# A change to a kernel

A Trainium2 kernel in Tile. Each change is traced through the code before it is run; then its result is given, and at the end why.

## The inputs

The reference program's inputs, by name, type and shape:

~~~text
x: float32 [32, 128, 128]
cond_1024: float32 [32, 128]
L0_cond_weight: float32 [128, 128]
L0_attn_W_qkv: float32 [128, 3072]
L0_attn_W_out: float32 [1024, 128]
L0_cond2_W_f: float32 [128, 128]
L0_cond2_b_f: float32 [128]
L0_cond2_W_i: float32 [128, 128]
L0_cond2_b_i: float32 [128]
L0_cond2_W_h: float32 [128, 128]
L0_cond2_b_h: float32 [128]
L0_ffn_cn_w1: float32 [128, 128]
L0_ffn_cn_b1: float32 [128]
L0_ffn_cn_w2: float32 [128, 64]
L0_ffn_cn_b2: float32 [64]
L0_ffn_cn_w3: float32 [64, 32]
L0_ffn_cn_b3: float32 [32]
L0_ffn_cn_w4: float32 [32, 1]
L0_ffn_cn_b4: float32 [1]
L0_ffn_gc_w1: float32 [128, 64]
L0_ffn_gc_b1: float32 [64]
L0_ffn_gc_w2: float32 [64, 32]
L0_ffn_gc_b2: float32 [32]
L0_ffn_gc_w3: float32 [32, 1]
L0_ffn_gc_b3: float32 [1]
L0_ffn_adaptive_range: float32 [1]
L1_cond_gate_w: float32 [384, 4]
L1_cond_gate_b: float32 [4]
L1_cond_time_w: float32 [128, 8]
L1_cond_time_b: float32 [8]
L1_cond_ew1: float32 [4, 128, 512]
L1_cond_eb1: float32 [4, 512]
L1_cond_ew2: float32 [4, 512, 128]
L1_cond_eb2: float32 [4, 128]
L1_cond_sw1: float32 [128, 512]
L1_cond_sb1: float32 [512]
L1_cond_sw2: float32 [512, 128]
L1_cond_sb2: float32 [128]
L1_attn_Wq: float32 [128, 128]
L1_attn_bq: float32 [128]
L1_attn_Wk: float32 [128, 128]
L1_attn_bk: float32 [128]
L1_attn_Wv: float32 [128, 128]
L1_attn_bv: float32 [128]
L1_attn_gamma: float32 [128]
L1_attn_beta: float32 [128]
L1_cond2_base_layer: float32 [128, 128]
L1_cond2_w1: float32 [128, 128]
L1_cond2_b1: float32 [128]
L1_cond2_w2: float32 [128, 2048]
L1_cond2_b2: float32 [2048]
L1_cond2_ln_g: float32 [128]
L1_cond2_ln_b: float32 [128]
L1_ffn_slot_init: float32 [64, 128]
L1_ffn_w1: float32 [256, 64]
L1_ffn_b1: float32 [64]
L1_ffn_w2: float32 [64, 64]
L1_ffn_b2: float32 [64]
L1_ffn_tau: float32 [1]
L1_ffn_Wih: float32 [384, 128]
L1_ffn_Whh: float32 [384, 128]
L1_ffn_bih: float32 [384]
L1_ffn_bhh: float32 [384]
L1_ffn_wq: float32 [128, 32]
L1_ffn_bq: float32 [32]
L1_ffn_wk: float32 [128, 32]
L1_ffn_bk: float32 [32]
L1_ffn_wv: float32 [128, 128]
L1_ffn_bv: float32 [128]
L1_ffn_ln_g: float32 [128]
L1_ffn_ln_b: float32 [128]
L1_ffn_wvp: float32 [128, 128]
L1_ffn_bvp: float32 [128]
L1_ffn_wo: float32 [128, 128]
L1_ffn_bo: float32 [128]
~~~

## The kernel

This version passes the check below. Parts that the changes do not touch are left out, as marked.

~~~python
import math
from contextlib import ExitStack
import numpy as np
import concourse.bacc as bacc
import concourse.bass as bass
import concourse.tile as tile
from concourse import mybir
from concourse.bass_utils import run_bass_kernel_spmd
F32 = mybir.dt.float32
BF16 = mybir.dt.bfloat16
U32 = mybir.dt.uint32
I32 = mybir.dt.int32
AF = mybir.ActivationFunctionType
ALU = mybir.AluOpType
AX = mybir.AxisListType
P = 128
B = 32
S = 128
D = 128
NT = B * S
CB = 4
CH = CB * S
NCH = NT // CH
NEG = -1e30
IMM = -3.0e38
LH = S // 3
def _rows(a):
    a = np.asarray(a)
    out = np.zeros((P, a.shape[1]), np.float32)
    out[: a.shape[0]] = a
    return out
def _col(v):
    v = np.asarray(v)
    return v.reshape(v.shape[0], 1)
def _rep(v, n=P):
    v = np.asarray(v).reshape(1, -1)
    return np.broadcast_to(v, (n, v.shape[1]))
def _const_causal():
    q, k = np.arange(P)[:, None], np.arange(P)[None, :]
    return np.where(k <= q, 0.0, NEG).astype(np.float32)
def _const_twist():
    t = np.zeros((P, P), np.float32)
    for j in range(P):
        t[(j + 64) % P, j] = 1.0 if j < 32 or j >= 96 else -1.0
    return t
def _const_headmask():
    p, j = np.arange(P)[:, None] % 32 // 8, np.arange(4)[None, :]
    return np.where(p == j, 1.0 / math.sqrt(8.0), 0.0).astype(np.float32)
def _const_rankmask():
    p, j = np.arange(P)[:, None] // 8 % 4, np.arange(4)[None, :]
    return (p == j).astype(np.float32)
def _const_reset():
    r = np.ones((P, CH), np.float32)
    r[:, ::S] = 0.0
    return r
def _const_before():
    e, j = np.arange(4)[:, None], np.arange(4)[None, :]
    return np.broadcast_to((j < e).astype(np.float32).reshape(1, 16), (2 * CB, 16))
EW = 512 + 512 + 4 + 1 + S
# ... lines 60 to 72 left out
def _packs(i):
# ... lines 74 to 78 left out
    base = [
# ... lines 80 to 92 left out
        ("cn_b2", _col(np.tile(n0("cn_b2"), 2))),
        ("cn_b3", _col(np.tile(n0("cn_b3"), 2))),
# ... lines 95 to 109 left out
        ("f_b1", _col(np.tile(f("b1"), 2))),
# ... lines 111 to 127 left out
    mix = [
        ("w_f", g("L0_cond2_W_f").T),
        ("w_i", g("L0_cond2_W_i").T),
        ("w_h", g("L0_cond2_W_h").T),
        ("reset", _const_reset()),
        ("cn_w1", n0("cn_w1")),
        ("cn_w2", n0("cn_w2")),
        ("cn_w3", np.tile(n0("cn_w3"), (2, 1))),
        ("cn_w4", np.tile(np.broadcast_to(n0("cn_w4"), (32, P)), (2, 1))),
        ("gc_w1", n0("gc_w1")),
        ("gc_w2", n0("gc_w2")),
        ("gc_w3", np.broadcast_to(n0("gc_w3"), (32, P))),
        ("twist", _const_twist()),
    ]
    moe = [
        ("gate_w", c("gate_w").reshape(3, P, 4).transpose(1, 0, 2).reshape(P, 12)),
        ("time_w", c("time_w")),
        ("gate_b", _rep(c("gate_b"), 2 * CB)),
        ("time_b", _rep(c("time_b"), 2 * CB)),
        ("before", _const_before()),
        ("experts", _rep(np.arange(4, dtype=np.float32), 2 * CB)),
        ("row0", 4.0 * np.arange(P, dtype=np.float32)[:, None]),
        ("sw1", c("sw1")),
        ("sw2", c("sw2").reshape(4, P, D).transpose(1, 0, 2).reshape(P, 4 * D)),
    ]
    attn1 = [
        ("wq", g("L1_attn_Wq")),
        ("wk", g("L1_attn_Wk")),
        ("wv", np.concatenate([g("L1_attn_Wv"), np.ones((P, 1), np.float32)], axis=1)),
        ("bv", _rep(g("L1_attn_bv"))),
        ("a_base", g("L1_cond2_base_layer")),
    ]
    lowr = [
        ("a_w1", g("L1_cond2_w1")),
        ("a_w2", g("L1_cond2_w2").reshape(P, 2, P, 8).transpose(0, 1, 3, 2).reshape(P, 16 * P)),
    ]
    ffn = [
        ("f_w1a", f("w1")[:D]),
        ("f_w1b", np.tile(f("w1")[D:], (1, 2))),
        ("f_w2", np.tile(f("w2"), (2, 1))),
        ("f_slotT", f("slot_init").T),
        ("f_wih", f("Wih").T),
        ("f_whh", f("Whh").T),
        ("f_wq", f("wq")),
        ("f_wk", f("wk")),
        ("f_wv", f("wv")),
        ("f_wvpT", f("wvp").T),
        ("f_wo", f("wo")),
        ("f_b2", _rep(f("b2"))),
        ("f_bv", _rep(f("bv"))),
        ("f_bo", _rep(f("bo"))),
    ]
    expert = [("expert", _expert_rows(c))]
    return {"expert": expert, "base": base, "attn0": attn0, "attn0o": attn0o, "mix": mix, "moe": moe, "attn1": attn1, "ffn": ffn, "lowr": lowr}
class Staggered:
    def __init__(self, *lags):
        self.lags, self.items, self.t = lags, [], 0
    def push(self, *stages):
        self.items.append(stages)
        self._step()
    def older(self, *stages):
        self.items.append(stages)
        self._stages(range(1, len(self.lags)))
    def newest(self):
        self._stages(range(1))
        self.t += 1
    def _stages(self, ks):
        for k in ks:
            n = self.t - self.lags[k]
            if 0 <= n < len(self.items) and k < len(self.items[n]) and self.items[n][k]:
                self.items[n][k]()
    def _step(self):
        self._stages(range(len(self.lags)))
        self.t += 1
    def flush(self):
        for _ in range(max(self.lags)):
            self._step()
def program(ctx, tc, out, xT, packs, where):
    nc = tc.nc
    pinned = []
    class Pinned:
        def __init__(self, engine, pinned):
            self.engine, self.pinned = engine, pinned
        def __getattr__(self, name):
            f = getattr(self.engine, name)
            def call(*args, **kwargs):
                ins = f(*args, **kwargs)
                return tc.keep_in_program_order(ins) if self.pinned else ins
            return call
    pinned_g = []
    V, T, G, A = Pinned(nc.vector, pinned), Pinned(nc.tensor, pinned), Pinned(nc.gpsimd, pinned_g), nc.scalar
    wpool = ctx.enter_context(tc.tile_pool(name="weights", bufs=1))
    psum = ctx.enter_context(tc.tile_pool(name="psum", bufs=1, space=bass.MemoryType.PSUM))
    small = ctx.enter_context(tc.tile_pool(name="small", bufs=1))
    loaded = {}
    def load(name, pool, eng):
        ap = packs[name]
        t = pool.tile([P, ap.shape[1]], F32, tag="w_" + name, name="w_" + name, bufs=1)
        n = ap.shape[1]
        step = 2048
        for c0 in range(0, n, step):
            c1 = min(n, c0 + step)
            eng.dma_start(t[:, c0:c1], ap[:, c0:c1])
        loaded[name] = t
    def w(name):
        pack, rows, c0, n = where[name]
        return loaded[pack][:rows, c0 : c0 + n]
    RING = "AABBBCCC"
    turn = {"all": 0, "scores": 0}
    short = []
    def bank(tag):
        return psum.tile([P, 512], F32, tag="ps" + tag, name="ps", bufs=RING.count(tag))
    def ps():
        if short:
            return bank("C")
        turn["all"] += 1
        return bank(RING[(turn["all"] - 1) % 8])
    def ps_scores():
        turn["scores"] += 1
        return bank(RING[(turn["scores"] - 1) % 5])
    def mm(out_, lhsT, rhs, start=True, stop=True):
        T.matmul(out_, lhsT=lhsT, rhs=rhs, start=start, stop=stop)
    def inner(ap, n):
        return ap.unsqueeze(2).to_broadcast([ap.shape[0], ap.shape[1], n])
    def outer(ap, n):
        return ap.unsqueeze(1).to_broadcast([ap.shape[0], n, ap.shape[1]])
    def tt(eng, out_, a, b, op):
        eng.tensor_tensor(out_, a, b, op)
    X = wpool.tile([P, NT], F32, tag="X", name="X")
    load("base", wpool, nc.sync)
    for g in range(NCH):
        (nc.sync if g % 2 else nc.scalar).dma_start(X[:, bass.ts(g, CH)], xT[:, bass.ts(g, CH)])
    def col(g):
        return X[:, bass.ts(g, CH)]
    def b3(ap):
        return ap.rearrange("p (b s) -> p b s", s=S)
    def halves(ap):
        return ap.rearrange("p (u t) -> p u t", u=2)
# ... lines 266 to 269 left out
    def stile(shape, name):
        return small.tile(shape, F32, tag=name, name=name)
    def rstd_of(var, shape, name, eps):
        t = stile(shape, name)
        V.tensor_scalar(t, var, eps, None, ALU.add)
        A.activation(t, t, AF.Sqrt)
        V.reciprocal(t, t)
        return t
    ysT = stile([P, B], "ysT")
    V.tensor_scalar(ysT, condT, float(1.0 / np.sqrt(np.float32(D))), None, ALU.mult)
    ys2 = stile([P, B], "ys2")
    tt(V, ys2, ysT, ysT, ALU.mult)
    cw2 = stile([P, D], "cw2")
    tt(V, cw2, w("cond_w"), w("cond_w"), ALU.mult)
    p_d = ps()
    mm(p_d[:, :B], cw2, ys2)
    dT = rstd_of(p_d[:, :B], [P, B], "dT", 1e-8)
    cst = stile([B, 6], "cst")
    V.bn_stats(cst, w("cond"))
    cmv = stile([B, 2], "cmv")
    V.bn_aggr(cmv, cst)
    crs = rstd_of(cmv[:, 1:2], [B, 1], "crs", 1e-5)
    ae = stile([B, D], "ae")
    V.tensor_scalar(ae, w("cond"), cmv[:, 0:1], crs, ALU.subtract, ALU.mult)
    aeT = stile([P, B], "aeT")
    p_ae = ps()
    T.transpose(p_ae[:, :B], ae, ident[:B, :B])
    V.tensor_scalar(aeT, p_ae[:, :B], w("a_ln_g"), w("a_ln_b"), ALU.mult, ALU.add)
    def act(*args, **kwargs):
        return tc.keep_in_program_order(A.activation(*args, **kwargs))
    silu_c = stile([P, B], "silu_c")
    mpool = ctx.enter_context(tc.tile_pool(name="mixs", bufs=2))
    left, right = ExitStack(), ExitStack()
    apool = left.enter_context(tc.tile_pool(name="a0", bufs=2))
    tpool = ctx.enter_context(tc.tile_pool(name="t2", bufs=2, side="right"))
    qpool = right.enter_context(tc.tile_pool(name="a0q", bufs=2, side="right"))
    load("attn0", qpool, nc.gpsimd)
    load("attn0o", apool, nc.gpsimd)
    load("mix", wpool, nc.sync)
    load("moe", wpool, nc.sync)
    load("attn1", wpool, nc.sync)
    load("ffn", wpool, nc.sync)
    load("lowr", qpool, nc.sync)
    w_qkv, w_out = w("w_qkv"), w("w_out")
    twice16 = wpool.tile([P, 2, P], BF16, tag="twice16", name="twice16")
    for u in range(2):
        V.tensor_copy(halves(twice16[:, u, :]), outer(ident[:, bass.ts(u, 64)], 2))
    bars16 = wpool.tile([P, P], BF16, tag="bars16", name="bars16")
    V.tensor_scalar(bars16, ident, NEG, None, ALU.mult)
    causal16 = qpool.tile([P, 3, 64], BF16, tag="causal16", name="causal16", bufs=1)
    V.memset(causal16[:, 0], 0.0)
    V.tensor_copy(causal16[:, 1:3], outer(causal[:, 0:64], 2))
    zeros = wpool.tile([P, S], F32, tag="zeros", name="zeros")
    G.memset(zeros, 0.0)
    def const(name, src, scale):
        t = stile([P, 1], name)
        V.tensor_scalar(t, src, scale, None, ALU.mult)
        return t
    hb3 = const("hb3", w("gc_b3"), 0.5)
    hb4 = const("hb4", w("cn_b4"), 0.5)
    ar7 = const("ar7", w("arange"), 0.7)
    ar3 = const("ar3", w("arange"), 0.3)
    hTs, qks, vs, oTs = {}, {}, {}, {}
    def modulated(g):
        bs = slice(g * CB, (g + 1) * CB)
        xs = qpool.tile([P, CH], F32, tag="xs", name="xs", bufs=1)
        tt(G, b3(xs), b3(col(g)), inner(ysT[:, bs], S), ALU.mult)
        p = ps()
        mm(p, w("cond_w"), xs)
        hTs[g] = qpool.tile([P, CH], F32, tag="hT", name="hT")
        tt(V, b3(hTs[g]), b3(p), inner(dT[:, bs], S), ALU.mult)
    def projections(h):
        g, u = h // 2, h % 2
        qks[h], vs[h] = {}, {}
        def qk(i):
            c0 = (4 * u + i // 2) * P + (i % 2) * 1024
            p = ps()
            mm(p, w_qkv[:, c0 : c0 + P], hTs[g])
            t = qpool.tile([P, CH], F32, tag="qk", name="qk", bufs=16)
            act(t, p, AF.Copy, scale=1.0 if i % 2 else 0.125)
            qks[h][i] = t
        def vv(b):
            c0 = 2048 + u * 512
            p = ps()
            mm(p, hTs[g][:, bass.ts(b, S)], w_qkv[:, c0 : c0 + 512])
            t = apool.tile([P, 8, 64], F32, tag="v", name="v", bufs=8)
            act(t, p.rearrange("p (h d) -> p h d", d=64), AF.Copy)
            o = apool.tile([P, 4, 64], F32, tag="vo", name="vo", bufs=8)
            nc.sync.dma_start(o[64:P], t[0:64, 4:8])
            vs[h][b] = t, o
        return [lambda i=i: qk(i) for i in range(8)] + [lambda b=b: vv(b) for b in range(4)]
    def unit(h, b):
        g = h // 2
        cs = bass.ts(b, S)
        q2 = slice(b * S, b * S + 64), slice(b * S + 64, b * S + S)
        at = {}
        if b == 0:
            oTs[h] = apool.tile([P, 4, CH], F32, tag="oT", name="oT")
        def scores():
            two = [ps()[:, 0 : 3 * S].rearrange("p (c k) -> p c k", k=192) for par in range(2)]
            for par in range(2):
                mm(two[par], twice16[:, 0, :], outer(causal16.rearrange("p u k -> p (u k)"), 2), stop=False)
            for late in (1, 0):
                for slot in range(2):
                    for k in range(4):
                        par, side = k % 2, (k // 2 + k) % 2
                        r = slice(64 * par, 64 * par + 64)
                        i = 2 * slot + side
                        o = two[par][64 * side : 64 * side + 64, slot, slice(0, S) if late else slice(S, 192)]
                        mm(o, qks[h][2 * i][r, q2[late]], qks[h][2 * i + 1][r, cs if late else q2[0]], start=False, stop=not late and slot == 1)
            s = apool.tile([P, 6, S], F32, tag="s_sb", name="s_sb", bufs=5)
            m6 = apool.tile([P, 2, 2, 3], F32, tag="s_max6", name="s_max6", bufs=5)
            nm = apool.tile([P, 2, 2], F32, tag="s_max", name="s_max", bufs=5)
            for par in range(2):
                V.tensor_reduce(m6[:, par], two[par].rearrange("p c (n k) -> p c n k", k=64), AX.X, ALU.max, negate=True)
                tt(V, nm[:, par], m6[:, par, :, 0], m6[:, par, :, 1], ALU.min)
                tt(V, s[:, 4:6, bass.ts(par, 64)], two[par][:, :, S:192], inner(m6[:, par, :, 2], 64), ALU.add)
                for slot in range(2):
                    act(s[:, 2 * par + slot], two[par][:, slot, 0:S], AF.Exp, bias=nm[:, par, slot : slot + 1])
            act(s[:, 4:6], s[:, 4:6], AF.Exp)
            sm = apool.tile([P, 8], F32, tag="s_sum", name="s_sum", bufs=5)
            late, early = s[:, 0:4], s[:, 4:6].rearrange("p c (n k) -> p (c n) k", k=64)
            if h == 2 * NCH - 1 and b >= CB - 2:
                V.tensor_reduce(sm[:, 0:4], late, AX.X, ALU.add)
                V.tensor_reduce(sm[:, 4:8], early, AX.X, ALU.add)
                V.reciprocal(sm, sm)
                tt(V, late, late, inner(sm[:, 0:4], S), ALU.mult)
                tt(G, early, early, inner(sm[:, 4:8], 64), ALU.mult)
            else:
                half = apool.tile([P, 4, 64], F32, tag="s_half", name="s_half")
                tt(G, half, late[:, :, 0:64], late[:, :, 64:128], ALU.add)
                part = apool.tile([P, 8, 32], F32, tag="s_part", name="s_part")
                tt(G, part[:, 0:4], half[:, :, 0:32], half[:, :, 32:64], ALU.add)
                tt(G, part[:, 4:8], early[:, :, 0:32], early[:, :, 32:64], ALU.add)
                V.tensor_reduce(sm, part, AX.X, ALU.add)
                V.reciprocal(sm, sm)
                tt(G, late, late, inner(sm[:, 0:4], S), ALU.mult)
                tt(G, early, early, inner(sm[:, 4:8], 64), ALU.mult)
            at["s"] = s
        def turned():
            pT = apool.tile([P, 6, S], F32, tag="pT", name="pT", bufs=3)
            p = ps()
            for i in range(4):
                T.transpose(p[:, bass.ts(i, S)], at["s"][:, i, :], ident)
            act(pT[:, 0:4], b3(p), AF.Copy)
            p = ps()
            for i in range(2):
                T.transpose(p[:, bass.ts(i, S)], at["s"][:, 4 + i, :], ident)
            V.tensor_copy(pT[:, 4:6], b3(p)[:, 0:2])
            at["pT"] = pT
        def values():
            p = ps()
            (v, vo), pT = vs[h][b], at["pT"]
            for late in (1, 0):
                for i in range(4):
                    slot, side = i // 2, i % 2
                    for par in range(2):
                        o = p[64 * par : 64 * par + 64, i * S + 64 * late : i * S + 64 * late + 64]
                        r = slice(0, P) if late else slice(64 * par, 64 * par + 64)
                        vh = v[r, 4 * par + i, :] if late or not par else vo[r, i, :]
                        mm(o, vh, pT[r, 2 * par + slot if late else 4 + slot, bass.ts(side, 64)])
            V.tensor_copy(oTs[h][:, :, cs], b3(p))
        def projected():
            u = h % 2
            p = ps()
            for m in range(4):
                mm(p, w_out[:, bass.ts(4 * u + m, D)], oTs[h][:, m, :], start=(m == 0), stop=(m == 3))
            tt(V, col(g), col(g), p, ALU.add)
        return [scores, turned, values] + ([projected] if b == CB - 1 else [])
    Fs = {}
    def recurrence(g, three):
        bs = slice(g * CB, (g + 1) * CB)
        F = mpool.tile([P, CH], F32, tag="F", name="F", bufs=3)
        I, C, R = three
        for name, t in (("f", F), ("i", I)):
            p = ps()
            mm(p, w("w_" + name), col(g))
            act(t, p, AF.Sigmoid, bias=w("b_" + name))
        if g == 0:
            act(silu_c, condT, AF.Sigmoid)
            tt(G, silu_c, silu_c, condT, ALU.mult)
        p = ps()
        mm(p, w("w_h"), col(g))
        act(C, p, AF.Identity, bias=w("b_h"))
        yield
        V.scalar_tensor_tensor(R, F, 1e-8, I, ALU.add, ALU.add)
        for k in range(2):
            V.reciprocal(R[:, bass.ts(k, CH // 2)], R[:, bass.ts(k, CH // 2)])
        yield
        tt(V, F, F, R, ALU.mult)
        tt(G, I, I, R, ALU.mult)
        tt(G, I, I, C, ALU.mult)
        V.tensor_scalar(F, F, 1e-8, None, ALU.add)
        yield
        for b in range(CB):
            cs = bass.ts(b, S)
            V.tensor_tensor_scan(C[:, cs], F[:, cs], zeros, condT[:, g * CB + b : g * CB + b + 1], ALU.mult, ALU.add)
            V.tensor_tensor_scan(
                b3(R)[:, b, ::-1], b3(F)[:, b, ::-1], zeros, 1.0, ALU.mult, ALU.add
            )
        tt(G, I, I, R, ALU.mult)
        yield
        V.tensor_tensor_scan(F, w("reset"), I, 0.0, ALU.mult, ALU.add)
        tt(V, F, F, C, ALU.add)
        Fs[g] = F
    def twisted(g0, cyc, turned):
# ... lines 476 to 478 left out
        at = {}
        def first():
            at["h1"] = []
            for g in gs:
                p = ps()
                mm(p, w("cn_w1"), Fs[g])
                h1 = mpool.tile([P, CH], F32, tag="h1", name="h1")
                act(h1, p, AF.Gelu, bias=w("cn_b1"))
                at["h1"].append(h1)
            if cyc == 0:
                gct = mpool.tile([P, nb], F32, tag="gct", name="gct")
                for k, g in enumerate(gs):
                    V.tensor_reduce(gct[:, k * CB : (k + 1) * CB], b3(Fs[g]), AX.X, ALU.add)
                V.tensor_scalar(gct, gct, 1.0 / S, None, ALU.mult)
                p = ps()
                mm(p[:64, :nb], w("gc_w1"), gct)
                at["g1"] = mpool.tile([64, nb], F32, tag="g1", name="g1")
                act(at["g1"], p[:64, :nb], AF.Gelu, bias=w("gc_b1"))
        def second():
            p = ps()
            for k in range(2):
                mm(p[64 * k : 64 * k + 64], w("cn_w2"), at["h1"][k])
            at["h2"] = mpool.tile([P, CH], F32, tag="h2", name="h2", bufs=1)
            act(at["h2"], p, AF.Gelu, bias=w("cn_b2"))
            if cyc == 0:
                p = ps()
                mm(p[:32, :nb], w("gc_w2"), at["g1"])
                at["g2"] = mpool.tile([32, nb], F32, tag="g2", name="g2")
                act(at["g2"], p[:32, :nb], AF.Gelu, bias=w("gc_b2"))
        def third():
# ... lines 509 to 512 left out
            at["h3"] = mpool.tile([64, CH], F32, tag="h3", name="h3", bufs=1)
            act(at["h3"], p[:64], AF.Gelu, bias=w("cn_b3"))
            if cyc == 0:
                p = ps()
                mm(p[:, :nb], w("gc_w3"), at["g2"])
                tg = mpool.tile([P, nb], F32, tag="tg", name="tg")
                act(tg, p[:, :nb], AF.Tanh, bias=hb3, scale=0.5)
                cBs[g0] = mpool.tile([P, nb], F32, tag="cB", name="cB")
                V.tensor_scalar(cBs[g0], tg, ar7, 0.1, ALU.mult, ALU.add)
        def fourth():
# ... lines 523 to 527 left out
            for k, g in enumerate(gs):
                th = mpool.tile([P, CH], F32, tag="th", name="th")
                act(th, two[k], AF.Tanh, bias=hb4, scale=0.5)
                at["th"].append(th)
            at["TF"] = turned
            if cyc == 0:
# ... lines 534 to 536 left out
        def coupled():
            for k, g in enumerate(gs):
                th = at["th"][k]
                cB = cBs[g0][:, k * CB : (k + 1) * CB]
                V.scalar_tensor_tensor(b3(th), b3(th), ar3, inner(cB, S), ALU.mult, ALU.add)
                F, TF = Fs[g], at["TF"][k]
                if cyc < 2:
                    v = mpool.tile([P, CH], F32, tag="h1", name="v")
                    tt(G, v, th, F, ALU.mult)
                tt(V, th, th, TF, ALU.mult)
                tt(G if k else V, F, F, th, ALU.add)
                if cyc < 2:
                    tt(V if cyc == 0 else G, turned[k], TF, v, ALU.subtract)
                if cyc == 2:
                    tt(G, col(g), col(g), Fs[g], ALU.add)
# ... lines 552 to 554 left out
    def routed(g0):
        nb = 2 * CB
        bs = slice(g0 * CB, g0 * CB + nb)
        def rt(shape, name, dt=F32):
            return mpool.tile(shape, dt, tag="r_" + name, name="r_" + name, bufs=1)
# ... lines 560 to 617 left out
        rows = small.tile([P, 2, nb], U32, tag=f"rows{g0}", name="rows")
# ... lines 619 to 622 left out
    def prepared():
        p = ps()
        mm(p[:, :B], w("a_w1"), aeT)
        ah = stile([P, B], "ah")
        act(ah, p[:, :B], AF.Gelu, bias=w("a_b1"))
        p = ps()
        for k in range(16):
            mm(p[:, bass.ts(k, B)], w("a_w2")[:, bass.ts(k, P)], ah)
        xab = mpool.tile([P, CH], F32, tag="h1", name="xab").rearrange("p (k b r) -> p k b r", k=2, r=8)
        for k in range(2):
            tt(
                V,
                xab[:, k].rearrange("p b r -> p r b"),
                p[:, bass.ts(k, 256)].rearrange("p (r b) -> p r b", b=B),
                inner(w("a_b2")[:, 8 * k : 8 * k + 8], B),
                ALU.add,
            )
        p = ps()
        for i in range(2):
            for k in range(2):
                T.transpose(
                    p[:, bass.ts(2 * i + k, P)], xab[:, i, 16 * k : 16 * k + 16, :].rearrange("p b r -> p (b r)"), ident
                )
        V.tensor_copy(xabT, p.rearrange("p (i k d) -> p i k d", k=2, d=P))
        smean = stile([P, 1], "smean")
        V.tensor_reduce(smean, w("f_slotT"), AX.X, ALU.add)
        V.tensor_scalar(smean, smean, 1.0 / NS, None, ALU.mult)
        p = ps()
        mm(p[:, 0:1], w("f_w1b"), smean)
        tt(V, cb1, p[:, 0:1], w("f_b1"), ALU.add)
        V.tensor_scalar(itau, w("f_tau"), -1.0, None, ALU.mult)
        tt(V, itau, itau, w("f_tau"), ALU.max)
        V.tensor_scalar(itau, itau, 0.1, None, ALU.add)
        V.reciprocal(itau, itau)
        V.tensor_scalar(b2t, w("f_b2"), itau, None, ALU.mult)
        tt(V, bg, w("f_bih"), w("f_bhh"), ALU.add)
        p = ps()
        for k in range(3):
            mm(p[:, bass.ts(k, NS)], w("f_whh")[:, bass.ts(k, P)], w("f_slotT"))
        for k in range(2):
            V.tensor_scalar(gh[:, k], p[:, bass.ts(k, NS)], bg[:, k : k + 1], None, ALU.add)
        V.tensor_scalar(ghn, p[:, 2 * NS : 3 * NS], w("f_bhh")[:, 2:3], 0.5, ALU.add, ALU.mult)
        p = ps()
        mm(p[:, :P], w("f_wvpT"), w("f_wo"))
        V.tensor_copy(wvo, p[:, :P])
        bx = stile([P, P], "cw2")
        V.tensor_scalar(bx, ones, w("f_bvp"), None, ALU.mult)
        p = ps()
        mm(p[:, :P], bx, w("f_wo"))
        tt(V, bvo, p[:, :P], w("f_bo"), ALU.add)
    NS = 64
    xabT = stile([P, 2, 2, P], "xabT")
    cb1 = stile([P, 1], "cb1")
    itau = stile([P, 1], "itau")
    b2t = stile([P, NS], "b2t")
    bg = stile([P, 3], "bg")
    gh = stile([P, 2, NS], "gh")
    ghn = stile([P, NS], "ghn")
    wvo = stile([P, P], "wvo")
    bvo = stile([P, P], "bvo")
    cBs = {}
    NH = 2 * NCH
    modulated(0)
    for piece in projections(0):
        piece()
    pipe = Staggered(0, 3, 4, 5)
    turned = {}
    running = []
    for h in range(NH):
        pieces = projections(h + 1) if h + 1 < NH else []
        for b in range(CB):
            k = h - 6
            cycle = b == 2 and 0 <= k < NH - 7 and k % 4 < 3
            work = []
            if cycle:
                if k % 4 == 0:
                    turned = [tpool.tile([P, CH], F32, tag="t2", name="tw") for _ in range(2)]
                work = twisted(2 * (k // 4), k % 4, turned)
                work[0]()
            (pipe.older if cycle else pipe.push)(*unit(h, b))
            for gen in list(running):
                if next(gen, gen) is gen:
                    running.remove(gen)
            if b == 1 and h >= 3 and h % 2 == 1:
                gen = recurrence((h - 3) // 2, [apool.tile([P, CH], F32, tag="rec%d" % i, name="rec", bufs=1) for i in range(3)])
                next(gen)
                running.append(gen)
            if b == 0 and h % 2 == 0 and h + 2 < NH:
                modulated(h // 2 + 1)
            if h == NH - 1 and b == 2:
                pinned_g.append(True)
            if cycle and h == NH - 2:
                prepared()
            if b == 3 and k >= 0 and k % 4 == 2:
                running.append(routed(2 * (k // 4)))
            for i in range(3):
                if pieces:
                    pieces[3 * b + i]()
                if work:
                    work[i + 1]()
            if work:
                pinned.append(True)
                pipe.newest()
                work[4]()
                pinned.pop()
    right.close()
    xpool = ctx.enter_context(tc.tile_pool(name="l1x", bufs=1, side="right", reuse_waits="tile"))
    pool = None
    hmask = w("hmask")
    V1 = []
    def rest_opened():
        nonlocal pool
        left.close()
        pool = ctx.enter_context(tc.tile_pool(name="l1", bufs=1, reuse_waits="tile"))
        for i in range(2):
            v = pool.tile([P, 2 * CB, 8, 32], F32, tag=f"v{i}", name="v1")
            G.memset(v[:, :, :, 8:32], 0.0)
            G.memset(v[:, :, :, 8:9], 1.0)
            V1.append((v, pool.tile([P, CB, 8, 32], F32, tag=f"vo{i}", name="v1o")))
    XMs, Rs, MVs, prep = {}, {}, {}, {}
    known = set()
    short.append(True)
    def experts(g):
        xm = XMs[g] = xpool.tile([P, CH], F32, tag="xm", name="xm", bufs=3)
        rows, wB = picks[g - g % 2]
        at = {}
        def fetch(i):
            b, r = i // 2, i % 2
            k = g % 2 * CB + b
            ew = at["ew", i] = xpool.tile([P, EW], F32, tag="ew", name="ew", bufs=5)
            G.indirect_dma_start(ew, None, table, bass.IndirectOffsetOnAxis(ap=rows[:, r, k : k + 1], axis=0))
        def shared_in(k):
            p = bank("B")
            mm(p, w("sw1")[:, bass.ts(k, P)], col(g))
            hid = at["hid", k] = xpool.tile([P, CH], F32, tag="he", name="hid", bufs=5)
            act(hid, p, AF.Gelu_apprx_tanh, bias=w("sb1")[:, k : k + 1])
        def shared_out(k):
            hid = at["hid", k]
            if k == 0:
                at["p"] = bank("A")
            mm(at["p"], w("sw2")[:, bass.ts(k, D)], hid, start=(k == 0), stop=(k == 3))
            if k == 3:
                act(xm, at["p"], AF.Identity, bias=w("sb2"))
        def chosen_in(i):
            if ("ew", i) not in at:
                fetch(i)
            ew = at["ew", i]
            p = bank("B")
            for j in range(4):
                mm(p[:, bass.ts(j, S)], ew[:, bass.ts(j, P)], col(g)[:, bass.ts(i // 2, S)])
            he = at["he", i] = xpool.tile([P, 4, S], F32, tag="he", name="he", bufs=5)
            for j in range(4):
                act(he[:, j, :], p[:, bass.ts(j, S)], AF.Gelu_apprx_tanh, bias=ew[:, 1024 + j : 1025 + j])
        def chosen_out(i):
            b, r = i // 2, i % 2
            k = g % 2 * CB + b
            cs = bass.ts(b, S)
            if i % 4 == 0:
                at["y"] = bank("A")
            y = at["y"][:, bass.ts(i % 4, S)]
            ew, he = at["ew", i], at["he", i]
            for j in range(4):
                mm(y, ew[:, 512 + j * P : 512 + (j + 1) * P], he[:, j, :], start=(j == 0), stop=(j == 3))
            t = xpool.tile([P, S], F32, tag="ye", name="ye", bufs=3)
            V.scalar_tensor_tensor(t, y, ew[:, 1028:1029], ew[:, 1029:EW], ALU.add, ALU.mult)
            V.scalar_tensor_tensor(xm[:, cs], t, wB[:, r, k : k + 1], xm[:, cs], ALU.mult, ALU.add)
# ... lines 789 to 791 left out
    def attention_inputs(g):
        xm = XMs[g]
        vf = mpool.tile([P, CB, D], F32, tag="h3", name="vf", bufs=1)
        qm = pool.tile([P, CB], F32, tag="qm", name="qm", bufs=2)
# ... lines 796 to 802 left out
        mask16 = pool.tile([P, CB, S], BF16, tag="mask16", name="mask16", bufs=2)
# ... lines 804 to 806 left out
        qT = pool.tile([P, CH], F32, tag="qT", name="qT", bufs=2)
        pk = ps()
        mm(pk, w("wk"), xm)
        kT = pool.tile([P, CH], F32, tag="kT", name="kT", bufs=2)
# ... lines 811 to 813 left out
        MVs[g] = pool.tile([P, CB, 2], F32, tag="mv", name="mv", bufs=2)
# ... lines 815 to 817 left out
        for b in range(CB):
            mm(p[:, bass.ts(b, S)], mask16[:, b, :], bars16)
        tt(V, mask16, b3(p), outer(causal, CB), ALU.add)
        yield
        p = ps()
        for b in range(CB):
            T.transpose(p[:, bass.ts(b, S)], xm[:, bass.ts(b, S)], ident)
        R = Rs[g] = pool.tile([P, CB, D], F32, tag="R", name="R", bufs=2)
        act(R, b3(p), AF.Copy)
        yield
        v, vo = V1[g % 2]
# ... lines 829 to 831 left out
    def attention(g, b):
# ... lines 833 to 835 left out
        at = {}
        def masks(hg):
            if hg == 0:
                at["km"] = pool.tile([P, 4, S], F32, tag="km", name="km")
                tt(G, at["km"], outer(kT[:, cs], 4), inner(hmask, S), ALU.mult)
                at["p"] = []
            p = ps_scores()
            mm(p[:, 0 : 2 * S], twice16[:, 1, :], outer(mask16[:, b], 2), stop=False)
            mm(p[:, 2 * S : 3 * S], twice16[:, 0, :], outer(mask16[:, b, 0:64], 2), start=False, stop=False)
            at["p"].append(p)
        def scores():
            for late in (1, 0):
                for hg in range(4):
                    r = slice(32 * hg, 32 * hg + 32)
                    for side in range(2):
                        p = at["p"][hg][64 * side : 64 * side + 64, 0 : 2 * S] if late else at["p"][hg][64 * side : 64 * side + 64, 2 * S : 3 * S]
                        keys = at["km"][r, 2 * side : 2 * side + 2, : S if late else 64]
                        mm(p, qT[r, q2[late]], keys, start=False, stop=not late)
        def highest(hg):
            if hg == 0:
                at["m6"] = pool.tile([P, 4, 6], F32, tag="s1m6", name="s1m6", bufs=2)
                at["nm"] = pool.tile([P, 4, 2], F32, tag="s1max", name="s1max", bufs=2)
            p = at["p"][hg][:, 0 : 3 * S].rearrange("p (c k) -> p c k", k=64)
            V.tensor_reduce(at["m6"][:, hg, :], p, AX.X, ALU.max, negate=True)
            if hg % 2:
                c = slice(hg - 1, hg + 1)
                tt(V, at["nm"][:, c], at["m6"][:, c, 0:4:2], at["m6"][:, c, 1:4:2], ALU.min)
        def weights(hg):
            if hg == 0:
                at["s"] = pool.tile([P, 12, S], F32, tag="s1", name="s1", bufs=2)
            for u in range(2):
                act(at["s"][:, 2 * hg + u, :], at["p"][hg][:, bass.ts(u, S)], AF.Exp, bias=at["nm"][:, hg, u : u + 1])
        def early(hg):
            p = at["p"][hg][:, 2 * S : 3 * S]
            tt(V, halves(at["s"][:, 8 + hg, :]), halves(p), inner(at["m6"][:, hg, 4:6], 64), ALU.add)
        def early_weights():
            if "e" not in at:
                act(at["s"][:, 8:12], at["s"][:, 8:12], AF.Exp)
            at["e"] = True
        def turned(c):
            p = at["t", c] = ps()
            for j in range(4):
                T.transpose(p[:, bass.ts(j, S)], at["s"][:, 4 * c + j, :], ident)
        def kept(c):
            if "pT" not in at:
                at["pT"] = pool.tile([P, 12, S], F32, tag="p1T", name="p1T", bufs=2)
            p = at["t", c]
            act(at["pT"][:, bass.ts(c, 4)], b3(p), AF.Copy)
        def values():
            p = at["v"] = ps()
            (v, vo), pT = V1[g % 2], at["pT"]
            for late in (1, 0):
                for hg in range(4):
                    for j in range(4):
                        side, u = j // 2, j % 2
                        o = p[32 * j : 32 * j + 32, hg * S + 64 * late : hg * S + 64 * late + 64]
                        r = slice(0, P) if late else slice(64 * u, 64 * u + 64)
                        k = 2 * hg + u if late else 8 + hg
                        vh = v[r, 2 * b + u, 2 * hg + side, :] if late or not u else vo[r, b, 2 * hg + side, :]
                        mm(o, vh, pT[r, k, 64 * side : 64 * side + 64])
        def valued():
            oS = mpool.tile([P, 4, S], F32, tag="th", name="oS")
            act(oS, b3(at["v"]), AF.Copy)
            at["o"] = oS
        def back():
            p = at["n"] = ps()
            for hg in range(4):
                T.transpose(p[:, bass.ts(hg, P)], at["o"][:, hg, :], ident)
        def sums():
            r = at["r"] = pool.tile([P, 16], F32, tag="rsum1", name="rsum1", bufs=2)
            V.reciprocal(r, at["n"].rearrange("p (h d) -> p h d", d=32)[:, :, 8])
        def normed():
            po = at["n"].rearrange("p (h d) -> p h d", d=32)
            o = pool.tile([P, 16, 8], F32, tag="o1", name="o1", bufs=2)
            V.scalar_tensor_tensor(o, po[:, :, 0:8], qm[:, b : b + 1], inner(at["r"], 8), ALU.mult, ALU.mult)
            Rb = Rs[g][:, b, :]
            tt(G, Rb, Rb, o.rearrange("p h d -> p (h d)"), ALU.add)
# ... lines 913 to 917 left out
    def moments(g, b):
        if (g, b) not in known:
            st = pool.tile([P, 6], F32, tag="st", name="st", bufs=2)
            V.bn_stats(st, Rs[g][:, b, :])
            V.bn_aggr(MVs[g][:, b, :], st)
        known.add((g, b))
    def root_of(var, name, eps):
        shape = [P, var.shape[1]]
        v, y, t = (pool.tile(shape, F32, tag=name + k, name=name, bufs=2) for k in "vyt")
        V.tensor_scalar(v, var, eps, None, ALU.add)
        V.tensor_scalar(t.bitcast(I32), v.bitcast(I32), 1, None, ALU.arith_shift_right)
        V.tensor_scalar(y.bitcast(I32), t.bitcast(I32), -1.0, float(0x5F3759DF), ALU.mult, ALU.add)
        for _ in range(3):
            tt(V, t, y, y, ALU.mult)
            V.scalar_tensor_tensor(t, t, -0.5, v, ALU.mult, ALU.mult)
            V.scalar_tensor_tensor(y, t, 1.5, y, ALU.add, ALU.mult)
        return y
    XCs, XNs, HSs, ALs, SIs, RZs, SNs, TKs, Ys, ATs = ({} for _ in range(10))
    W4 = CB * NS
    def s4(ap):
        return ap.rearrange("p (b s) -> p b s", s=NS)
    LWs = {}
    def layer_made(r):
        k, e = r // 2, slice(64 * (r % 2), 64 * (r % 2) + 64)
        rb = mpool.tile([P, CB, S], F32, tag="h3", name="rb", bufs=1)
        tt(G, rb[e], outer(xabT[e, 1, k, :], CB), inner(w("umask")[e], S), ALU.mult)
        yield
        two = [ps(), ps()]
        for i in range(2):
            e = slice(64 * (r % 2) + 32 * i, 64 * (r % 2) + 32 * i + 32)
            mm(two[i], xabT[e, 0, k, :], rb[e].rearrange("p b s -> p (b s)"))
        for i in range(2):
            lw = LWs[2 * r + i] = mpool.tile([P, CB, D], F32, tag="h1", name="lw")
            tt(V, lw, b3(two[i]), outer(w("a_base"), CB), ALU.add)
    def after_attention(g, alone=False):
        R, mv = Rs[g], MVs[g]
# ... lines 954 to 956 left out
        nm = pool.tile([P, CB], F32, tag="nmr", name="nmr", bufs=2)
# ... lines 958 to 970 left out
        xc = XCs[g] = mpool.tile([P, CH], F32, tag="F", name="xc", bufs=3)
# ... lines 972 to 980 left out
        xn = XNs[g] = pool.tile([P, CB, D + 1], F32, tag="xn", name="xn", bufs=2)
        G.memset(xn[:, :, D : D + 1], 1.0)
        p = ps()
        for b in range(CB):
            T.transpose(p[:, bass.ts(b, S)], xc[:, bass.ts(b, S)], ident)
        act(xn[:, :, 0:D], b3(p), AF.Copy)
    def hidden_alone(g):
        p = HSs[g, 0]
        HSs[g, 0] = mpool.tile([P, CH], F32, tag="h2", name="hs", bufs=1)
        act(HSs[g, 0][:NS], p[:NS], AF.Gelu, bias=cb1[:NS])
    def hidden(r):
        p = HSs[r]
        HSs[r] = mpool.tile([P, CH], F32, tag="h2", name="hs", bufs=1)
        act(HSs[r], p, AF.Gelu, bias=cb1)
    def routes_top(g):
        alone = (g, 0) in HSs
        e = slice(0, NS) if alone else slice(g % 2 * NS, g % 2 * NS + NS)
        hs = HSs[g, 0] if alone else HSs[g // 2]
        p = ps()
        for b in range(CB):
            mm(p[:, bass.ts(b, NS)], hs[e, bass.ts(b, S)], w("f_w2")[e])
        two = tpool.tile([P, CH], F32, tag="t2", name="lg").rearrange("p (k b s) -> p k b s", k=2, s=NS)
# ... lines 1003 to 1005 left out
        m8 = pool.tile([P, CB, 8], F32, tag="m8", name="m8", bufs=2)
# ... lines 1007 to 1012 left out
    def routes_exp(*gs):
        for g in gs:
            lg, mr = ALs[g]
            act(lg, lg, AF.Exp)
    def routes(g):
        lg, mr = ALs[g]
        tt(V, lg, lg, mr, ALU.mult)
        sm = pool.tile([P, CB], F32, tag="smr", name="smr")
        V.tensor_reduce(sm, lg, AX.X, ALU.add)
        V.reciprocal(sm, sm)
        al = pool.tile([P, CB, NS], F32, tag="al", name="al", bufs=2)
# ... lines 1024 to 1032 left out
        rd = pool.tile([P, 2], F32, tag="rd", name="rd")
        V.tensor_scalar(rd, p3[:, :, D], 1e-8, None, ALU.add)
        V.reciprocal(rd, rd)
        si = pool.tile([P, 2, D], F32, tag="si", name="si")
# ... lines 1037 to 1040 left out
        alT = ATs[g] = pool.tile([P, 2, S], F32, tag="alT", name="alT", bufs=2)
        act(alT, p[:, : 2 * S].rearrange("p (q s) -> p q s", s=S), AF.Copy)
        yield
        p = ps()
        for q in range(2):
            T.transpose(p[:, bass.ts(q, P)], si[:, q, :], ident)
        siT = SIs[g] = pool.tile([P, W4], F32, tag="siT", name="siT", bufs=2)
        act(siT, p[:, :W4], AF.Copy)
    def slots_new(g):
        siT = SIs[g]
        p = ps()
        for k in range(2):
            ks = bass.ts(k, P)
            mm(p[:, bass.ts(k, W4)], w("f_wih")[:, ks], siT)
        rz = pool.tile([P, 2, W4], F32, tag="rz", name="rz", bufs=2)
        r, z = rz[:, 0, :], rz[:, 1, :]
# ... lines 1057 to 1064 left out
        n = pool.tile([P, W4], F32, tag="n", name="n", bufs=2)
# ... lines 1066 to 1070 left out
        sn = SNs[g] = pool.tile([P, W4], F32, tag="sn", name="sn", bufs=2)
# ... lines 1072 to 1075 left out
        for k, (wt, bt) in enumerate((("f_wq", "f_bq"), ("f_wk", "f_bk"))):
            mm(p[:32, bass.ts(k, W4)], w(wt), sn)
            t = pool.tile([32, W4], F32, tag=wt, name="slot_qk")
            act(t, p[:32, bass.ts(k, W4)], AF.Identity, bias=w(bt))
            qk.append(t)
        p = ps()
        for b in range(CB):
            mm(p[:64, bass.ts(b, D)], sn[:, bass.ts(b, NS)], w("f_wv"))
        sv = pool.tile([64, CB, D], F32, tag="svs", name="svs", bufs=2)
# ... lines 1085 to 1093 left out
        m = pool.tile([P, 2], F32, tag="sl_max", name="sl_max", bufs=2)
        V.tensor_reduce(m, p3, AX.X, ALU.max)
        s = pool.tile([P, 2, NS], F32, tag="sl_s", name="sl_s", bufs=2)
        tt(V, s, p3, inner(m, NS), ALU.subtract)
        TKs[g] = s, m, sv
    def slots_exp(*gs):
        for g in gs:
            act(TKs[g][0], TKs[g][0], AF.Exp, scale=float(32 ** -0.5))
    def slots_told(g):
        s, m, sv = TKs[g]
        sn = SNs[g]
        pinned.append(True)
        V.tensor_reduce(m, s, AX.X, ALU.add)
        V.reciprocal(m, m)
        tt(V, s, s, inner(m, NS), ALU.mult)
        pinned.pop()
        yield
        p = ps()
# ... lines 1112 to 1115 left out
        pT = pool.tile([64, 2, P], F32, tag="sl_pT", name="sl_pT")
        act(pT, p[:64, : 2 * P].rearrange("p (q s) -> p q s", s=P), AF.Copy)
        y = Ys[g] = pool.tile([P, 2, D], F32, tag="y", name="y", bufs=2)
        act(y, p[:, 2 * D :].rearrange("p (q d) -> p q d", d=D), AF.Copy)
        yield
        ot = mpool.tile([P, CB, D], F32, tag="h1", name="ot")
        p4 = ps()
        for b in range(CB):
            T.transpose(p4[:, bass.ts(b, S)], col(g)[:, bass.ts(b, S)], ident)
        act(ot, b3(p4), AF.Copy)
        p = ps()
        for q in range(2):
            qs = bass.ts(q, D)
            for e in range(2):
                es = slice(64 * e, 64 * e + 64)
                mm(p[es, qs], pT[:, q, es], sv[:, 2 * q + e, :])
        tt(V, y, y, p[:, : 2 * D].rearrange("p (q d) -> p q d", d=D), ALU.add)
        yield
        mv = pool.tile([P, 2, 2], F32, tag="ymv", name="ymv", bufs=2)
        for q in range(2):
            st = pool.tile([P, 6], F32, tag="st", name="st", bufs=2)
# ... lines 1137 to 1146 left out
        yT = pool.tile([P, 2 * P], F32, tag="yT", name="yT")
# ... lines 1148 to 1152 left out
        sv = pool.tile([P, 2, D], F32, tag="sv", name="sv")
# ... lines 1154 to 1165 left out
    def beta_added(g):
        G.tensor_scalar(col(g), col(g), w("beta"), None, ALU.add)
    TURN, NP = 24 + 2 * CB, NCH // 2
    END = TURN * NP
    plan = {}
    def at(i, f, *args):
        plan.setdefault(i, []).append((f, args))
    at(24, routed, NCH - 4)
    at(26, routed, NCH - 2)
    def first_pieces():
# ... lines 1176 to 1178 left out
        def tick():
            for gen in list(running):
                if next(gen, gen) is gen:
                    running.remove(gen)
        def several(*fs):
            for f in fs:
                f()
        def cycle(g0, cyc, turned, k, n):
            several(*ins[k : k + n])
            for i, f in enumerate(twisted(g0, cyc, turned)):
                several(f, *outs[k + i : min(k + i + 1, k + n)])
        several(pipe.push, ins[0], tick, pipe.push, ins[1], fetches[0], tick, outs[0], fetches[1])
        several(pipe.push, ins[2], outs[1], tick, fetches[2], pipe.push, ins[3], outs[2], fetches[3], pipe.push, outs[3])
        pinned_g.clear()
        tick()
        cycle(NCH - 4, 1, turned, 4, 4)
        cycle(NCH - 4, 2, turned, 8, 3)
        gen = recurrence(NCH - 1, [apool.tile([P, CH], F32, tag="rec%d" % i, name="rec", bufs=1) for i in range(3)])
        next(gen)
        running.append(gen)
        several(ins[11], ins[12], tick, outs[11], ins[13], tick, outs[12], ins[14], tick, outs[13], outs[14], tick)
        rest_opened()
        for _ in attention_inputs(0):
            pass
        last = [tpool.tile([P, CH], F32, tag="t2", name="tw") for _ in range(2)]
        for cyc in range(3):
            cycle(NCH - 2, cyc, last, 15 + 3 * cyc, 3)
    for r in range(NP):
        a, c = 2 * r, 2 * r + 1
# ... lines 1208 to 1214 left out
        if r == NP - 1:
            for g, n in ((a, t - 2), (c, t + 2)):
                at(n, after_attention, g, True)
                at(n + 5, hidden_alone, g)
                at(n + 6, routes_top, g)
# ... lines 1220 to 1237 left out
        at(t + 25, slots_exp, a, c)
        t += TURN + 5 if r < NP - 2 else TURN - 1
        at(t, slots_told, a)
        at(t + (2 if r < NP - 2 else 4), slots_told, c)
    line = []
    def advance(item=None, between=()):
        line.append(item)
        w1, t1, v1, b1 = (line[-k] if k <= len(line) else None for k in (2, 3, 4, 5))
        def do(it, name, *args):
            if it:
                it[name](*args)
        first, last = between or ((), ())
        pinned.append(True)
        do(t1, "turned", 0)
        do(w1, "highest", 0)
# ... lines 1253 to 1284 left out
        for f in last:
            f()
        pinned.pop()
    def steps(i):
        for gen in list(running):
            if next(gen, gen) is gen:
                running.remove(gen)
        for f, args in plan.get(i, []):
            gen = f(*args)
            if gen is not None and next(gen, gen) is not gen:
                running.append(gen)
    for i in range(END + 2 * TURN):
        r, k = i // TURN, i % TURN
        if i < 24:
# ... lines 1299 to 1302 left out
            continue
        if r < NP and k == 0:
            ins, outs, _ = (p + q for p, q in zip(experts(2 * r), experts(2 * r + 1)))
            ins[0]()
        if k < 3 and 1 <= r <= NP:
            advance()
        if k >= 24 and r < NP:
            b = k - 23
            if k == 24:
                inputs = attention_inputs(2 * r + 1)
            between = [], [lambda: steps(i)]
            if k < 26:
                between[0].append(lambda: next(inputs))
            if k < 27:
                between[1].append(lambda: next(inputs, None))
            advance(attention(2 * r + b // CB, b % CB) if b < 2 * CB else None, between)
            continue
        if r < NP:
# ... lines 1321 to 1328 left out
def build(inputs):
    nc = bacc.Bacc("TRN2", target_bir_lowering=False, num_devices=1)
    x = np.asarray(inputs["x"])
    arrays = {"in_xT": np.ascontiguousarray(x.transpose(2, 0, 1).reshape(D, NT))}
    where = {}
    for pack, parts in _packs(inputs).items():
        c0 = 0
        cols = []
        for name, a in parts:
            where[name] = (pack, a.shape[0], c0, a.shape[1])
            c0 += a.shape[1]
            cols.append(_rows(a))
        arrays["in_" + pack] = np.concatenate(cols, axis=1)
    args = {
        n: nc.dram_tensor(n, a.shape, mybir.dt.from_np(a.dtype), kind="ExternalInput").ap() for n, a in arrays.items()
    }
    out = nc.dram_tensor("out_x", (B, S, D), F32, kind="ExternalOutput").ap()
    with tile.TileContext(nc) as tc, ExitStack() as ctx:
        packs = {n[3:]: ap for n, ap in args.items() if n != "in_xT"}
        program(ctx, tc, out, args["in_xT"], packs, where)
    return nc, arrays
def kernel(**inputs):
    nc, arrays = build(inputs)
    r = run_bass_kernel_spmd(nc, [arrays], core_ids=[0])
    return r.results[0]["out_x"]
~~~

## The check

Each version is built for the chip and then run in the instruction-level simulator with its race detector on. The run must end, and the outputs must be finite and agree with the reference within bounds. A version can fail by a data race, a semaphore race, a deadlock, NaN or inf, wrong values, a read of memory that it has not written, or a refusal by the build. The simulator fills memory that was never written with NaN and refuses most reads of bytes that still belong to an earlier tile. Tile gives a tile its slot at its first write; tiles of one tag take their slots in the order in which the code first writes them, while other ready work may be reordered; a deadlock over slots is found when the kernel is built. The race detector takes semaphore waits and drains, with what follows from them, as order. Queue order serves between TensorE's matmuls and transposes, except in the row-tile case below; on another engine it does not order a compute instruction's write after an earlier compute instruction's read, whatever the distance. It also counts as data races, when nothing orders them, two engines on one PSUM bank and 32-partition quadrant, reads included; two matmuls from different row tiles of one tiling mode into one bank and quadrant; and two Pool instructions in which different Q7 cores both read or both write the same 16 partitions, the cores being counted from each operand's start partition. A wait on an engine's compute instruction covers its earlier compute instructions. Most reads of SBUF or PSUM bytes last written under another tensor's name are refused, padding included.

## Change 1, to the kernel above

~~~diff
--- before.py
+++ after.py
@@ -185,9 +185,10 @@
     def push(self, *stages):
         self.items.append(stages)
         self._step()
-    def older(self, *stages):
+    def comes(self, *stages):
         self.items.append(stages)
-        self._stages(range(1, len(self.lags)))
+    def stages(self, *ks):
+        self._stages(ks)
     def newest(self):
         self._stages(range(1))
         self.t += 1
@@ -330,6 +331,7 @@
     ar7 = const("ar7", w("arange"), 0.7)
     ar3 = const("ar3", w("arange"), 0.3)
     hTs, qks, vs, oTs = {}, {}, {}, {}
+    on_vector = []
     def modulated(g):
         bs = slice(g * CB, (g + 1) * CB)
         xs = qpool.tile([P, CH], F32, tag="xs", name="xs", bufs=1)
@@ -411,7 +413,10 @@
             p = ps()
             for i in range(4):
                 T.transpose(p[:, bass.ts(i, S)], at["s"][:, i, :], ident)
-            act(pT[:, 0:4], b3(p), AF.Copy)
+            if on_vector:
+                V.tensor_copy(pT[:, 0:4], b3(p))
+            else:
+                act(pT[:, 0:4], b3(p), AF.Copy)
             p = ps()
             for i in range(2):
                 T.transpose(p[:, bass.ts(i, S)], at["s"][:, 4 + i, :], ident)
@@ -699,7 +704,12 @@
                     turned = [tpool.tile([P, CH], F32, tag="t2", name="tw") for _ in range(2)]
                 work = twisted(2 * (k // 4), k % 4, turned)
                 work[0]()
-            (pipe.older if cycle else pipe.push)(*unit(h, b))
+                pipe.comes(*unit(h, b))
+                on_vector.append(True)
+                pipe.stages(1)
+                on_vector.pop()
+            else:
+                pipe.push(*unit(h, b))
             for gen in list(running):
                 if next(gen, gen) is gen:
                     running.remove(gen)
@@ -711,20 +721,22 @@
                 modulated(h // 2 + 1)
             if h == NH - 1 and b == 2:
                 pinned_g.append(True)
-            if cycle and h == NH - 2:
-                prepared()
             if b == 3 and k >= 0 and k % 4 == 2:
                 running.append(routed(2 * (k // 4)))
             for i in range(3):
                 if pieces:
                     pieces[3 * b + i]()
                 if work:
+                    if i == 0:
+                        pipe.stages(2, 3)
                     work[i + 1]()
             if work:
                 pinned.append(True)
                 pipe.newest()
                 work[4]()
                 pinned.pop()
+                if h == NH - 2:
+                    prepared()
     right.close()
     xpool = ctx.enter_context(tc.tile_pool(name="l1x", bufs=1, side="right", reuse_waits="tile"))
     pool = None
~~~

### Trace

1. The diff, hunk by hunk.
 - `Staggered`: `older` is replaced by `comes` (append only) and `stages(*ks)` (runs the named stages without moving `t`). `newest` is kept.
 - A new Python list `on_vector`; it occupies no chip memory.
 - `turned`: the copy from a PSUM bank to `pT[:, 0:4]` goes to Vector when `on_vector` holds something, otherwise to ScalarE.
 - Main loop, cycle branch: `comes`, then stage 1 under `on_vector`; other trips still call `push`.
 - `prepared()` moves from before the pieces to after `work[4]()`. It touches tags `h1`, `cw2`, `ah`, `smean`, its named results and seven `ps()` banks.
 - Stages 2 and 3 run after piece 6 and before `work[1]()`.

2. Is each stage still run once per trip? The lags are 0, 3, 4, 5. The constants give NCH = 8 and NH = 16. A cycle needs b = 2, 0 <= k < 9 and k % 4 < 3, so h = 6, 7, 8, 10, 11, 12, 14. At h = 6, b = 2, `t` is 26. `comes` makes the list 27 long. Stage 1 takes item 23, which is (5, 3). Stage 2 takes item 22, (5, 2). Stage 3 takes item 21, (5, 1), which has only three stages, so `k < len(self.items[n])` skips it. `newest` runs item 26's scores and sets `t` to 27. At h = 14 the numbers are t = 58 and items 55, 54, 53: the same pattern. `work` is nonempty on every cycle trip, so the `i == 0` line always fires, and only once. Nothing is lost or doubled.

3. Can a leftover caller of `older` break? The printed calls are `pipe.push`, `comes`, `stages` and `newest`. Lines 1176 to 1178 are left out, and nothing is inferred from them.

4. Is the Vector copy legal? `p` is [128, 512] fp32 in PSUM, `b3(p)` is [128, 4, 128], and `pT[:, 0:4]` is [128, 4, 128] fp32 in SBUF. There is one PSUM input and an SBUF output. The Trainium skill's PSUM page lets VectorE read PSUM at element alignment and take at most one tensor input from there; both hold. Every element of planes 0 to 3 is written, and planes 4 and 5 by the following `V.tensor_copy`, so no NaN byte is left for `values`.

5. Who orders the new copy? The reader is the matmul in `values`, through `pT[r, 2 * par + slot if late else 4 + slot, ...]`, on TensorE. The dependency is a tracked read after write of a named tile, now on Vector. The four transposes into `p` precede the copy by the same tracking, and the next tile in that bank waits for the release that depends on the copy. The same holds for the 4:6 copy, which takes a different `ps()` tile. No hand-made semaphore is involved, so moving it from ScalarE removes no written wait.

6. Can the slot of `pT` be overwritten early? `pT` has 3 buffers. On a cycle trip `turned` for item t-3 is coded before `values` for item t-4; two tiles are live, items t-3 and t-4. The third slot belongs to item t-5, whose `values` was coded a trip earlier. The release waits on those matmuls, so this closes.

7. Does postponing `values` past piece 6 starve another tag? Piece 6 is `qk(6)` of h+1; it needs the slot 16 tiles back in `qk`, that of head group h-1, last read by `scores` of (h-1, 3), coded in the previous h. Piece 8 is `vv(0)` of h+1, which needs `v` and `vo` of (h-1, 0); its `values` ran at (h, 0). `stages(2, 3)` comes at i = 0, before piece 8. For b = 3, `vv(3)` needs (h-1, 3), whose `values` runs in the `push` before the pieces. `oT` has 2 buffers, and `projected` of h-1 still comes at (h+1, 0). No reader falls behind the writer that needs its slot.

8. PSUM ring: `ps()` is now called in another order within the trip, but equally often, so the phase is the same afterwards. Could a bank's reader be coded after a later claimant? `turned`, `qk`, `values` and each printed part of `twisted` read their banks before returning. `scores` holds two banks and consumes them itself. `prepared` holds one at a time across its seven calls. Hidden lines of `routed`, `third` and `fourth` cannot be checked. On the printed lines every slot wait points to earlier code, which also suits the instructions kept in program order: a kept instruction waits only on earlier code, and no cycle forms.

9. `prepared()` at h = 14: k = 8, a cycle with cyc = 0. The order of tag `h1` (2 buffers) was h1, h1, `xab`, v, v; now it is h1, h1, v, v, `xab`. `xab` takes the slot of the first v, written by Pool in `tt(G, v, th, F, ALU.mult)` and read by Vector in the cyc 0 subtract. Both are coded before `xab`. `xab` is also written by Vector: is a write after a read on one engine ordered? Slot release depends on all accessors, and `s_max6`, both written and read by Vector, rotates through the same mechanism. The release covers the subtract.

10. Are results of `prepared` read too soon now? `xabT` is read in `layer_made`, `cb1` in `hidden`, and `b2t`, `gh`, `ghn`, `wvo` and `bvo` belong to the layer 1 steps; all are issued after the loop. `a_w2` lives in `lowr` in `qpool`, and `right.close()` comes after the loop, while `prepared` ends within trip h = 14. `pinned.pop()` precedes it, so its Vector work stays free to move as before. `cw2` is rewritten for `bx` long after its setup reader, under a tracked slot.

11. Values: the arithmetic of `prepared` and `values` is unchanged, and an fp32 copy on Vector gives the same numbers as ScalarE Copy within any bound. `values` of (h-1, 2) moving past generator ticks touches only `oTs[h-1]`, which the printed recurrence steps do not read. The difference is in timing.

12. Weighing: no fault is found. The riskiest new access is `xab` in the slot of v, closed by the subtract being coded earlier and by the release; next is the Vector write of `pT[:, 0:4]`, closed by tracked dependencies to `values`. What remains is hidden lines and a bank held across a yield. The forecast is a pass.

Verdict before the run: it passes the check (chance of passing: 88 in 100).

### Result

The version passed the check.

## Why change 1 passed

A near version deadlocked:

~~~text
DeadlockException: Deadlock detected!
Tile xab_5913 (needed by I-5914, InstTensorTensor from kernel.py::215) is waiting for a slot of tag 'h1' of pool 'mixs' (bufs=2); all of that tag's slots are held by h1_5867, h1_5871.
If the tiles on a line above must be live at the same time, raise bufs= for their tag or give some of them another tag.
  line 1363, in kernel: nc, arrays = build(inputs)
  line 1358, in build: with tile.TileContext(nc) as tc, ExitStack() as ctx:
~~~

From that version to this one:

~~~diff
--- before.py
+++ after.py
@@ -722,6 +722,4 @@
             if h == NH - 1 and b == 2:
                 pinned_g.append(True)
-            if cycle and h == NH - 2:
-                prepared()
             if b == 3 and k >= 0 and k % 4 == 2:
                 running.append(routed(2 * (k // 4)))
@@ -738,4 +736,6 @@
                 work[4]()
                 pinned.pop()
+                if h == NH - 2:
+                    prepared()
     right.close()
     xpool = ctx.enter_context(tc.tile_pool(name="l1x", bufs=1, side="right", reuse_waits="tile"))
~~~

The place that could most easily have broken is tag `h1` of pool `mixs`, two slots. At h = 14, `first()` fills both with `h1` tiles, and `second()` reads them in `mm(p[64 * k : 64 * k + 64], w("cn_w2"), at["h1"][k])`. The near version called `prepared()` between these, so `xab` wanted a third slot while both were held by tiles whose readers came later in the code. Its message says so: `xab_5913` waits, held by `h1_5867` and `h1_5871`.

Here `prepared()` stands after `work[4]()`, so the readers of both `h1` tiles and of both `v` tiles are coded first, and the slot wait points only backwards.

The first kernel also called `prepared()` before `second()` and passed: other ready work may be reordered, so `second()` could run ahead of `xab`. The near version likely lost that through PSUM. `xab` gates the transposes in `prepared()`, hence their bank; same-tag banks are first written in code order. Moving `values` behind `prepared()` puts one more `ps()` between that bank and the one `second()` takes: seven turns of the 8-long ring rather than six. Ring position depends on left-out lines, and the message names only `h1`, so that half is likely.

On a chip. No chip run of this version is shown, and a pass in the simulator leaves that open.

The trace in hindsight. The forecast was right. Step 9 decided it: it lists the `h1` order as h1, h1, v, v, `xab`, and sees every earlier user coded before `xab`; step 8 gives the general form, slot waits on earlier code. It did not say that the old place put `xab` before the reads in `second()`, the danger the near version shows. Recounted: cycles at h = 6, 7, 8, 10, 11, 12, 14; items 55, 54, 53 at t = 58; seven `ps()` calls in `prepared()`; pieces 6, 8 and 11. The order of stages in `work` rests on left-out lines of `twisted`, and the hidden banks of step 8 on those of `twisted` and `routed`; the pass settles those doubts for the simulator only.

To carry over. When a helper that takes a slot of a shared tag is moved among the stages of a pipeline, check that the readers of every tile filling that tag are coded before it. If they are not, count whether the PSUM ring still lets those readers run ahead, since one bank request moved across the helper can remove that.
